# A change to a kernel

A Trainium2 kernel in raw Bass. Each change is traced through the code before it is run; then its result is given, and at the end why.

## The inputs

From the reference program:

~~~python
kernel_name = 'mk_recurrent_d1_jaxref_r8_0c49fc'
~~~

The reference program's inputs, by name, type and shape:

~~~text
L0_attn_x: float32 [2, 512, 512]
L0_attn_wq_a: float32 [192, 512]
L0_attn_q_norm_w: float32 [192]
L0_attn_wq_b: float32 [6144, 192]
L0_attn_wkv_a: float32 [128, 512]
L0_attn_kv_norm_w: float32 [64]
L0_attn_wkv_b: float32 [8192, 64]
L0_attn_wo: float32 [512, 4096]
L0_ffn_W_base: float32 [512, 512]
L0_ffn_b_base: float32 [512]
L0_ffn_W_router: float32 [8, 512]
L0_ffn_lora_A: float32 [8, 16, 512]
L0_ffn_lora_B: float32 [8, 512, 16]
~~~

## The kernel

This version passes the check below.

~~~python
import concourse.bass as bass
from concourse import mybir
from contextlib import ExitStack
f32 = mybir.dt.float32
f32r = mybir.dt.float32r
f16 = mybir.dt.float16
bf16 = mybir.dt.bfloat16
u32 = mybir.dt.uint32
ALU = mybir.AluOpType
ACT = mybir.ActivationFunctionType
AX = mybir.AxisListType
P = 128
B, S, D = 2, 512, 512
NT = B * S // P
KD = D // P
NH, NOPE, ROPE, VD = 32, 128, 64, 128
QL, KL = 192, 64
NE, R = 8, 16
EPS_LN, EPS_RMS = 1e-5, 1e-6
LORA_SCALE = 32.0 / 16.0
NQ = S // P
HP = 2
NP = NH // HP
GP = 2
NI = NP // GP
UPI = GP * B * HP
NU = NI * UPI
SPI = UPI * NQ
NN = NU * NQ
OPI = GP * B
NO = NI * OPI
C1 = QL + KL + ROPE + NE * R + NE
cQ, cC, cK, cH, cL = 0, QL, QL + KL, QL + KL + ROPE, QL + KL + ROPE + NE * R
PS = 1024.0
MASKED = -1e37
CONSTS = 13
wQ = 0
wR = wQ + HP * 256
wK = wR + 2 * HP * ROPE
WAF = wK + HP * KL
wV = 0
wO = wV + HP * KL
WMF = wO + HP * D
def fillers(it, s):
    pair, uu, qt = it * GP + s // 16, (s % 16) // 4, s % 4
    out = []
    if qt == 0 and UPI * it + s // 4 + 2 < NU:
        out.append(("q", UPI * it + s // 4 + 2))
    if uu == 0 and qt == 1 and pair + 1 < NP:
        out.append(("A", pair + 1))
    if s % 8 == 5 and OPI * it + s // 8 >= 1:
        out.append(("OT", OPI * it + s // 8 - 1))
    if s in (2, 3) and it == 0:
        out.append(("HT", s - 2))
    if s in OUT_STEPS:
        out.append(("out", NT * (it - 1) + OUT_STEPS.index(s)) if it else ("ffn", OUT_STEPS.index(s)))
    if s in M_STEPS:
        out.append(("M", GP * it + M_STEPS.index(s)))
    return out
OUT_STEPS = [6, 7, 10, 11, 14, 15, 18, 19]
M_STEPS = [22, 26]
LAG_A, LAG_D = 1, 1
START = [("A", 0), ("q", 0), ("q", 1)]
DRAIN = [("OT", NO - 1)] + [("out", NT * (NI - 1) + t) for t in range(NT)]
RING = {}
for _item in START + [i for it in range(NI) for s in range(SPI) for i in fillers(it, s)] + DRAIN:
    RING[_item] = len(RING)
ORDER = list(RING)
DR = {_item: _n + 1 for _n, _item in enumerate(i for i in ORDER if i[0] != "q")}
RPI = sum(len(fillers(1, s)) for s in range(SPI))
DPI = RPI - UPI
def W(it, value, rate):
    return value if isinstance(it, int) else it * rate + (value - rate)
def attention_kernel(nc, x, w1, wb, lbt, wp, qw, kvw, bb, cosq, sinq, cosk, sink, identd, maskd, identbd,
                     iotad, out):
    ctx = ExitStack()
    with ctx:
        def sb(name, shape, dt=f32):
            return ctx.enter_context(nc.sbuf_tensor(name, shape, dt))
        def sem(name):
            return ctx.enter_context(nc.semaphore(name))
        bank = [ctx.enter_context(nc.psum_tensor(f"bank{i}", [P, 512], f32)) for i in range(8)]
        sBank, tBank, oBank, rBank = bank[0:2], bank[2:4], bank[4:6], bank[6:8]
        ident = sb("ident", [P, P])
        identb = sb("identb", [P, P], bf16)
        mask = sb("mask", [P, P], bf16)
        CQ = sb("CQ", [P, S])
        SQ = sb("SQ", [P, S])
        CK = sb("CK", [P, NQ, ROPE])
        SK = sb("SK", [P, NQ, ROPE])
        qwb = sb("qwb", [P, QL])
        kvwb = sb("kvwb", [P, KL])
        kvcol = sb("kvcol", [P, 1])
        kvs = sb("kvs", [P, 1])
        bbb = sb("bbb", [P, D])
        iota = sb("iota", [P, NE])
        lbT = sb("lbT", [P, D])
        kTh, kTl = sb("kTh", [P, B * S], f32r), sb("kTl", [P, B * S], f32r)
        ch, cl = sb("ch", [P, NT, KL], f16), sb("cl", [P, NT, KL], f16)
        R1, R2, R3 = (sb(f"R{i}", [P, B * S], f32r) for i in (1, 2, 3))
        gate = sb("gate", [P, NT, D])
        Wbuf = sb("Wbuf", [P, 2 * (WAF + WMF)])
        WA = [Wbuf[:, i * WAF:(i + 1) * WAF] for i in range(2)]
        WM = [Wbuf[:, 2 * WAF + i * WMF:2 * WAF + (i + 1) * WMF] for i in range(2)]
        with ExitStack() as early:
            wbh, wbl = (early.enter_context(nc.sbuf_tensor(n, [P, KD, D], f32r)) for n in ("wbh", "wbl"))
        acc = sb("acc", [P, NT, D])
        xTh, xTl = sb("xTh", [P, KD, B * S], f32r), sb("xTl", [P, KD, B * S], f32r)
        hwT = sb("hwT", [P, NT, P])
        w1raw = Wbuf[:, 0:KD * C1].rearrange("p (k c) -> p k c", k=KD)
        wbraw = Wbuf[:, KD * D:2 * KD * D].rearrange("p (k c) -> p k c", k=KD)
        QWh = [sb(f"QWh{i}", [P, 2, HP, P], f32r) for i in range(2)]
        QWl = [sb(f"QWl{i}", [P, 2, HP, P], f32r) for i in range(2)]
        q32 = [sb(f"q32_{i}", [P, S]) for i in range(2)]
        qs = [sb(f"qs{i}", [P, S]) for i in range(2)]
        nmax = sb("nmax", [P, 8])
        sums = sb("sums", [P, 4, NQ * HP])
        rinv = sb("rinv", [P, 2, NQ * HP])
        s_x = [sem(f"x{t}") for t in range(NT)]
        s_const, s_w1d, s_wbd = sem("constants_loaded"), sem("w1_loaded"), sem("wb_loaded")
        s_wa = [sem(f"query_weights{i}_loaded") for i in range(2)]
        s_wm = [sem(f"merge_weights{i}_loaded") for i in range(2)]
        s_wh, s_wl = sem("weights_high"), sem("weights_low")
        s_dv, s_sq = sem("vector_chain"), sem("sqrt_done")
        s_rms = sem("rms_done")
        s_varq = sem("variance_ready")
        s_xn, s_xt, s_xh, s_xl = sem("xn_ready"), sem("xT_psum"), sem("xT_high"), sem("xT_low")
        s_pr, s_prc = sem("proj_psum"), sem("proj_copied")
        s_id, s_cf, s_qn, s_qd, s_kc, s_ch = (sem("identity_loaded"), sem("latents_normed"), sem("qn_ready"),
                                              sem("qn_doubled"), sem("kc_ready"), sem("latents_high"))
        s_ms = sem("mean_squares_ready")
        s_qk, s_qkh, s_qkl = sem("kcqn_psum"), sem("kcqn_high"), sem("kcqn_low")
        s_pool = sem("gpsimd_chain")
        s_ed, s_ex = sem("router_gap_ready"), sem("router_exp")
        s_hw, s_wt = sem("lora_hidden_ready"), sem("expert_weights_ready")
        s_sig, s_g = sem("sigmoid_ready"), sem("gate_ready")
        s_full, s_drained = sem("filler_psum"), sem("filler_drained")
        s_hi = sem("filler_high")
        s_wrh, s_wr = sem("rope_weights_high"), sem("rope_weights_split")
        s_sw = [sem(f"q_swapped{i}") for i in range(2)]
        s_qc, s_qv, s_qa, s_qh, s_ql = sem("q_copied"), sem("q_sin"), sem("q_roped"), sem("q_high"), sem("q_low")
        s_S, s_max, s_exp = sem("scores"), sem("row_max"), sem("row_exp")
        s_T, s_ph, s_pl = sem("probsT"), sem("probsT_high"), sem("probsT_low")
        s_PV, s_ri, s_o = sem("latent_out"), sem("row_sums_inverted"), sem("latent_out_normed")
        s_acc, s_acc0 = sem("acc_added"), sem("acc_zeroed")
        s_fin, s_fm, s_fx, s_xr, s_out = (sem("attn_out_final"), sem("gated"), sem("residual_added"),
                                          sem("x_reloaded"), sem("stored"))
        def unit_of(n):
            return n // NQ
        start_ctx = ExitStack()
        def st(name, shape, dt=f32):
            return start_ctx.enter_context(nc.sbuf_tensor(name, shape, dt))
        w1h, w1l = st("w1h", [P, KD, C1], f32r), st("w1l", [P, KD, C1], f32r)
        xin = [st(f"xin{i}", [P, D]) for i in range(4)]
        xn = [st(f"xn{i}", [P, D]) for i in range(2)]
        pr = st("pr", [P, NT, C1])
        qn = st("qn", [P, NT, 256])
        kc = st("kc", [P, NT, KL + ROPE])
        stats = st("stats", [P, NT, 6])
        mv = st("mv", [P, NT, 2])
        rstd = st("rstd", [P, NT])
        ms = st("ms", [P, NT, 2])
        cf = st("cf", [P, NT, KL])
        t2 = st("t2", [P, NT, ROPE])
        top = st("top", [P, NT, 8])
        topi = st("topi", [P, NT, 8], u32)
        idx = st("idx", [P, NT, 2])
        gap = st("gap", [P, NT])
        eg = st("eg", [P, NT])
        p12 = st("p12", [P, 2, NT])
        oh = st("oh", [P, 2, NT, NE])
        kvw_s = st("kvw_s", [P, KL])
        hw = st("hw", [P, NT, NE * R])
        start_ctx.close()
        qh = [sb(f"qh{i}", [P, S], f32r) for i in range(4)]
        ql = [sb(f"ql{i}", [P, S], f32r) for i in range(4)]
        Pr = [sb(f"probs{i}", [P, S]) for i in range(4)]
        Ph = [sb(f"probsTh{i}", [P, S], f16) for i in range(4)]
        Pl = [sb(f"probsTl{i}", [P, S], f16) for i in range(4)]
        osb = [sb(f"osb{i}", [P, NQ, P]) for i in range(2)]
        OTh, OTl = sb("OTh", [P, GP, B * S], f32r), sb("OTl", [P, GP, B * S], f32r)
        Mh, Ml = sb("Mh", [P, GP, D], f32r), sb("Ml", [P, GP, D], f32r)
        block = ctx.enter_context(nc.Block())
        x_t = x.rearrange("b (q p) d -> p (b q) d", p=P)
        out_t = out.rearrange("b (q p) d -> p (b q) d", p=P)
        xres = [Wbuf[:, t * D:(t + 1) * D] for t in range(NT)]
        @block.sync
        def _(sp):
            for t in range(NT):
                if t >= 4:
                    sp.wait_ge(s_xn, t - 3)
                sp.dma_start(xin[t % 4][:, :], x_t[:, t, :]).then_inc(s_x[t], 16)
                if t == 1:
                    sp.dma_start(w1raw, w1).then_inc(s_w1d, 16)
                if t == 3:
                    sp.dma_start(wbraw, wb).then_inc(s_wbd, 16)
            def load(it, p, pair, which):
                if which == 0:
                    sp.dma_start(WA[p % 2], wp[pair, :, 0:WAF]).then_inc(s_wa[p % 2], 16)
                else:
                    sp.dma_start(WM[p % 2], wp[pair, :, WAF:WAF + WMF]).then_inc(s_wm[p % 2], 16)
            sp.wait_ge(s_wl, 1)
            load(0, 0, 0, 0)
            load(0, 1, 1, 0)
            sp.wait_ge(s_wl, 2)
            load(0, 0, 0, 1)
            load(0, 1, 1, 1)
            sp.wait_ge(s_drained, DR["A", 0])
            sp.wait_ge(s_wr, 1)
            load(0, 2, 2, 0)
            def swap(it, u):
                i = u % 2
                sp.wait_ge(s_qc, W(it, u + 1, UPI))
                sp.dma_start(qs[i][KL:P:2, :], q32[i][KL + 1:P:2, :]).then_inc(s_sw[i], 16)
                sp.dma_start(qs[i][KL + 1:P:2, :], q32[i][KL:P:2, :]).then_inc(s_sw[i], 16)
            def step(it, k, s):
                for kind, p in fillers(k, s):
                    if kind == "q":
                        swap(it, p)
                for kind, p in fillers(k, s - 4) if s >= 4 else ():
                    if kind in ("A", "M") and p + 2 < NP:
                        sp.wait_ge(s_drained, W(it, DR[kind, p], DPI))
                        if kind == "A":
                            sp.wait_ge(s_wr, W(it, p + 1, GP))
                        nxt = p + 2 if isinstance(it, int) else sp.snap(it * GP + (p + 2 - GP * k))
                        load(it, p, nxt, 0 if kind == "A" else 1)
            swap(0, 0)
            swap(0, 1)
            for s in range(SPI):
                step(0, 0, s)
            with sp.Fori(1, NI - 2) as i:
                for s in range(SPI):
                    step(i, 1, s)
            for k in (NI - 2, NI - 1):
                for s in range(SPI):
                    step(k, k, s)
            sp.wait_ge(s_drained, DR["M", NP - 1])
            sp.dma_start(Wbuf[:, :].rearrange("p (t d) -> p t d", t=NT), x_t).then_inc(s_xr, 16)
            for t in range(NT):
                sp.wait_ge(s_fx, t + 1)
                sp.dma_start(out_t[:, t, :], acc[:, t, :]).then_inc(s_out, 16)
            sp.wait_ge(s_out, 16 * NT)
        @block.tensor
        def _(pe):
            pe.wait_ge(s_id, 16)
            three = ((0, 0), (0, 1), (1, 0))
            def x_transposes(t):
                pe.wait_ge(s_xn, t + 1)
                if t >= 2:
                    pe.wait_ge(s_xl, t - 1)
                for k in range(KD):
                    mm = pe.transpose(bank[t % 2][:, k * P:(k + 1) * P], xn[t % 2][:, k * P:(k + 1) * P], ident[:, :])
                mm.then_inc(s_xt, 1)
            def project(t):
                pe.wait_ge(s_xl, t + 1)
                if t == 0:
                    pe.wait_ge(s_wl, 1)
                if t >= 2:
                    pe.wait_ge(s_prc, t - 1)
                n, tok = 0, slice(t * P, (t + 1) * P)
                for k in range(KD):
                    for a, b in three:
                        mm = pe.matmul(bank[2 + t % 2][:, 0:C1], (xTh, xTl)[a][:, k, tok],
                                       (w1h, w1l)[b][:, k, :], start=(n == 0), stop=(n == 3 * KD - 1))
                        n += 1
                mm.then_inc(s_pr, 1)
            def key_query_transposes(t):
                if t % NQ == 0:
                    b = t // NQ
                    pe.wait_ge(s_kc, b + 1)
                    pe.wait_ge(s_qn, b + 1)
                    pe.wait_ge(s_qd, b + 1)
                if t >= 2:
                    pe.wait_ge(s_qkl, t - 1)
                for j, src in enumerate((kc[:, t, :], qn[:, t, 0:P], qn[:, t, P:2 * P])):
                    mm = pe.transpose(bank[4 + t % 2][:, j * P:(j + 1) * P], src, ident[:, :])
                mm.then_inc(s_qk, 1)
            x_transposes(0)
            for t in range(NT):
                if t + 1 < NT:
                    x_transposes(t + 1)
                project(t)
            def ring_slot(it, item):
                r = RING[item]
                if r >= 2:
                    kind, i = ORDER[r - 2]
                    if kind == "q":
                        pe.wait_ge(s_qc, W(it, i + 1, UPI))
                    else:
                        pe.wait_ge(s_drained, W(it, DR[kind, i], DPI))
                return rBank[r % 2]
            def absorb(it, p):
                dst = ring_slot(it, ("A", p))
                pe.wait_ge(s_wa[p % 2], W(it, 16 * (p // 2 + 1), 16 * GP // 2))
                w = WA[p % 2]
                for c in range(2):
                    for h in range(HP):
                        o = (c * HP + h) * KL
                        mm = pe.matmul(dst[:, o:o + KL], w[:, wQ + h * 256 + c * P:wQ + h * 256 + (c + 1) * P],
                                       w[:, wK + h * KL:wK + (h + 1) * KL], start=True, stop=True)
                mm.then_inc(s_full, 1)
            def query(it, u):
                p, b, h = u // 4, (u // 2) % 2, u % 2
                dst = ring_slot(it, ("q", u))
                if u % 4 == 0:
                    pe.wait_ge(s_drained, W(it, DR["A", p], DPI))
                    pe.wait_ge(s_wr, W(it, p + 1, GP))
                h_, l_ = QWh[p % 2], QWl[p % 2]
                cols = slice(b * S, (b + 1) * S)
                work = ((h_, 0, R1), (h_, 0, R2), (l_, 0, R1), (h_, 1, R3), (l_, 1, R3))
                for n, (w, c, r) in enumerate(work):
                    mm = pe.matmul(dst[:, :], w[:, c, h, :], r[:, cols], start=(n == 0), stop=(n == 4))
                mm.then_inc(s_full, 1)
            def merge(it, p):
                dst = ring_slot(it, ("M", p))
                pe.wait_ge(s_wm[p % 2], W(it, 16 * (p // 2 + 1), 16 * GP // 2))
                w = WM[p % 2]
                for h in range(HP):
                    mm = pe.matmul(dst[h * KL:(h + 1) * KL, :], w[:, wV + h * KL:wV + (h + 1) * KL],
                                   w[:, wO + h * D:wO + (h + 1) * D], start=True, stop=True)
                mm.then_inc(s_full, 1)
            def out_transposes(it, ob):
                dst = ring_slot(it, ("OT", ob))
                pe.wait_ge(s_o, W(it, ob + 1, OPI))
                for q in range(NQ):
                    mm = pe.transpose(dst[:, q * P:(q + 1) * P], osb[ob % 2][:, q, :], ident[:, :])
                mm.then_inc(s_full, 1)
            def out_project(it, ot):
                g, t = ot // NT, ot % NT
                dst = ring_slot(it, ("out", ot))
                if t == 0:
                    pe.wait_ge(s_drained, W(it, DR["OT", OPI * (g + 1) - 1], DPI))
                n = 0
                for j in range(GP):
                    for a, b in three:
                        mm = pe.matmul(dst[:, :], (OTh, OTl)[a][:, j, t * P:(t + 1) * P], (Mh, Ml)[b][:, j, :],
                                       start=(n == 0), stop=(n == 3 * GP - 1))
                        n += 1
                mm.then_inc(s_full, 1)
            def lora_transposes(it, g):
                dst = ring_slot(it, ("HT", g))
                pe.wait_ge(s_hw, 1)
                for j in range(4):
                    mm = pe.transpose(dst[:, j * P:(j + 1) * P], hw[:, 4 * g + j, :], ident[:, :])
                mm.then_inc(s_full, 1)
            def linear(it, t):
                dst = ring_slot(it, ("ffn", t))
                if t == 0:
                    pe.wait_ge(s_wl, 2)
                    pe.wait_ge(s_drained, DR["HT", 1])
                n, tok = 0, slice(t * P, (t + 1) * P)
                for k in range(KD):
                    for a, b in three:
                        pe.matmul(dst[:, :], (xTh, xTl)[a][:, k, tok], (wbh, wbl)[b][:, k, :],
                                  start=(n == 0), stop=False)
                        n += 1
                pe.matmul(dst[:, :], hwT[:, t, :], lbT[:, :], start=False, stop=True).then_inc(s_full, 1)
            fill = {"HT": lora_transposes, "ffn": linear, "A": absorb, "q": query, "M": merge, "OT": out_transposes, "out": out_project}
            def scores(it, n):
                u, qt = unit_of(n), n % NQ
                b = (u // 2) % 2
                if qt == 0:
                    pe.wait_ge(s_ql, W(it, u + 1, UPI))
                w = (qt + 1) * P
                dst = sBank[n % 2]
                for m, (a, k) in enumerate(((qh, kTh), (qh, kTl), (ql, kTh))):
                    pe.matmul(dst[:, 0:w], a[u % 4][:, qt * P:(qt + 1) * P], k[:, b * S:b * S + w],
                              start=(m == 0), stop=False)
                pe.matmul(dst[:, w - P:w], identb[:, :], mask[:, :], start=False, stop=True).then_inc(s_S, 1)
            def transposes(it, n):
                pe.wait_ge(s_exp, W(it, n + 1, SPI))
                if n >= 2:
                    pe.wait_ge(s_pl, W(it, n - 1, SPI))
                for k in range(n % NQ + 1):
                    mm = pe.transpose(tBank[n % 2][:, k * P:(k + 1) * P], Pr[n % 4][:, k * P:(k + 1) * P], ident[:, :])
                mm.then_inc(s_T, 1)
            def times_latents(it, n):
                u, qt = unit_of(n), n % NQ
                b, h, ob = (u // 2) % 2, u % 2, u // 2
                pe.wait_ge(s_pl, W(it, n + 1, SPI))
                if h == 0 and qt == 0 and ob >= 2:
                    pe.wait_ge(s_o, W(it, ob - 1, OPI))
                dst = oBank[ob % 2][:, (qt * HP + h) * KL:(qt * HP + h + 1) * KL]
                m, last = 0, 3 * (qt + 1) - 1
                for k in range(qt + 1):
                    for a, c in ((Ph, ch), (Ph, cl), (Pl, ch)):
                        mm = pe.matmul(dst, a[n % 4][:, k * P:(k + 1) * P], c[:, b * NQ + k, :],
                                       start=(m == 0), stop=(m == last))
                        m += 1
                mm.then_inc(s_PV, 1)
            for t in range(NQ):
                key_query_transposes(t)
            for kind, i in START:
                fill[kind](0, i)
            for t in range(NQ, NT):
                key_query_transposes(t)
            def step(it, k, s):
                n = SPI * k + s
                transposes(it, n)
                if n + 2 < NN:
                    scores(it, n + 2)
                for kind, i in fillers(k, s):
                    fill[kind](it, i)
                if n >= 2:
                    times_latents(it, n - 2)
            pe.wait_ge(s_xl, NT)
            pe.wait_ge(s_prc, NT)
            pe.wait_ge(s_qkl, NT)
            scores(0, 0)
            scores(0, 1)
            for s in range(SPI):
                step(0, 0, s)
            with pe.Fori(1, NI - 1) as i:
                for s in range(SPI):
                    step(i, 1, s)
            for s in range(SPI):
                step(NI - 1, NI - 1, s)
            times_latents(0, NN - 2)
            times_latents(0, NN - 1)
            for kind, i in DRAIN:
                fill[kind](0, i)
        @block.scalar
        def _(act):
            pairs = ((ident, identd), (identb, identbd), (mask, maskd), (CQ, cosq), (SQ, sinq), (CK, cosk),
                     (SK, sink), (iota, iotad), (lbT, lbt))
            for dst, src in pairs:
                act.dma_start(dst[:], src).then_inc(s_id if dst is ident else s_const, 16)
            act.dma_start(qwb[:, :], qw.partition_broadcast(P)).then_inc(s_const, 16)
            act.dma_start(kvwb[:, :], kvw.partition_broadcast(P)).then_inc(s_const, 16)
            act.dma_start(bbb[:, :], bb.partition_broadcast(P)).then_inc(s_const, 16)
            for h in range(HP):
                act.dma_start(kvcol[h * KL:(h + 1) * KL, :], kvw.rearrange("(c a) -> c a", a=1)).then_inc(s_const, 16)
            def high_x(t):
                act.wait_ge(s_xt, t + 1)
                act.activation(xTh[:, :, t * P:(t + 1) * P], bank[t % 2][:, :].rearrange("p (k t) -> p k t", k=KD),
                               ACT.Copy).then_inc(s_xh, 1)
            def copy_projection(t):
                act.wait_ge(s_pr, t + 1)
                act.activation(pr[:, t, :], bank[2 + t % 2][:, 0:C1], ACT.Copy).then_inc(s_prc, 1)
            def root(t):
                act.wait_ge(s_varq, t + 1)
                act.activation(rstd[:, t:t + 1], mv[:, t, 1:2], ACT.Sqrt).then_inc(s_sq, 1)
            root(0)
            act.wait_ge(s_w1d, 16)
            act.activation(w1h[:, :, :], w1raw, ACT.Copy).then_inc(s_wh, 1)
            root(1)
            high_x(0)
            act.wait_ge(s_wbd, 16)
            act.activation(wbh[:, :, :], wbraw, ACT.Copy).then_inc(s_wh, 1)
            def copies(b):
                ts = slice(b * NQ, (b + 1) * NQ)
                act.wait_ge(s_cf, b + 1)
                act.activation(ch[:, ts, :], cf[:, ts, :], ACT.Copy).then_inc(s_ch, 1)
                act.wait_ge(s_qn, b + 1)
                act.activation(qn[:, ts, QL:256], qn[:, ts, P:QL], ACT.Copy).then_inc(s_qd, 1)
            for t in range(NT):
                if t + 2 < NT:
                    root(t + 2)
                if t + 1 < NT:
                    high_x(t + 1)
                copy_projection(t)
                if t == NT - 3:
                    copies(0)
                if t % NQ == NQ - 1:
                    b = t // NQ
                    act.wait_ge(s_ms, b + 1)
                    act.activation(ms[:, b * NQ:(b + 1) * NQ, :], ms[:, b * NQ:(b + 1) * NQ, :], ACT.Sqrt)\
                       .then_inc(s_rms, 1)
            def high_kq(t):
                act.wait_ge(s_qk, t + 1)
                src = bank[4 + t % 2]
                for j, dst in enumerate((kTh, R1, R3)):
                    c = act.activation(dst[:, t * P:(t + 1) * P], src[:, j * P:(j + 1) * P], ACT.Copy)
                c.then_inc(s_qkh, 1)
            def high(it, item):
                kind, i = item
                r = RING[item]
                src = rBank[r % 2]
                if kind == "A":
                    act.wait_ge(s_full, W(it, r + 1, RPI))
                    act.activation(QWh[i % 2][:, :, :, 0:KL], src[:, 0:4 * KL].rearrange("p (c h k) -> p c h k", c=2, h=2),
                                   ACT.Copy).then_inc(s_hi, 1)
                    act.activation(QWh[i % 2][:, :, :, KL:P],
                                   WA[i % 2][:, wR:wR + 4 * ROPE].rearrange("p (c h k) -> p c h k", c=2, h=2),
                                   ACT.Copy).then_inc(s_wrh, 1)
                if kind == "q":
                    act.wait_ge(s_full, W(it, r + 1, RPI))
                    if i >= 2:
                        act.wait_ge(s_ql, W(it, i - 1, UPI))
                    act.activation(q32[i % 2][:, :], src[:, :], ACT.Copy).then_inc(s_qc, 1)
                if kind == "M":
                    act.wait_ge(s_full, W(it, r + 1, RPI))
                    act.activation(Mh[:, i % GP, :], src[:, :], ACT.Identity, scale=kvs[:, 0:1]).then_inc(s_hi, 1)
                if kind == "OT":
                    act.wait_ge(s_full, W(it, r + 1, RPI))
                    act.activation(OTh[:, (i // B) % GP, (i % B) * S:(i % B + 1) * S], src[:, :], ACT.Copy).then_inc(s_hi, 1)
            def high_query(it, u):
                act.wait_ge(s_qa, W(it, u + 1, UPI))
                if u >= 4:
                    act.wait_ge(s_S, W(it, NQ * (u - 3), SPI))
                act.activation(qh[u % 4][:, :], q32[u % 2][:, :], ACT.Copy).then_inc(s_qh, 1)
            def exps(it, n):
                u, qt = unit_of(n), n % NQ
                w = (qt + 1) * P
                act.wait_ge(s_max, W(it, n + 1, SPI))
                act.activation(Pr[n % 4][:, 0:w], sBank[n % 2][:, 0:w], ACT.Exp, bias=nmax[:, n % 8:n % 8 + 1],
                               scale=1.0, accum_out=sums[:, (u // 2) % 4, qt * HP + u % 2:qt * HP + u % 2 + 1])\
                   .then_inc(s_exp, 1)
            def high_probs(it, n):
                w = (n % NQ + 1) * P
                act.wait_ge(s_T, W(it, n + 1, SPI))
                if n >= 4:
                    act.wait_ge(s_PV, W(it, n - 3, SPI))
                act.activation(Ph[n % 4][:, 0:w], tBank[n % 2][:, 0:w], ACT.Copy, scale=PS).then_inc(s_ph, 1)
            for t in range(NQ):
                high_kq(t)
            high(0, ("A", 0))
            copies(1)
            high(0, ("q", 0))
            high_query(0, 0)
            for t in range(NQ, NT):
                high_kq(t)
            high(0, ("q", 1))
            high_query(0, 1)
            act.wait_ge(s_ed, 1)
            act.activation(eg[:, :], gap[:, :], ACT.Exp).then_inc(s_ex, 1)
            def step(it, k, s):
                n = SPI * k + s
                high_probs(it, n)
                for item in fillers(k, s - 1) if s else ():
                    if item[0] != "q":
                        high(it, item)
                if n + 2 < NN:
                    exps(it, n + 2)
                for item in fillers(k, s):
                    if item[0] == "q":
                        high(it, item)
                if s % 4 == 3 and UPI * k + s // 4 + 2 < NU:
                    high_query(it, UPI * k + s // 4 + 2)
            act.wait_ge(s_hw, 1)
            exps(0, 0)
            exps(0, 1)
            for s in range(SPI):
                step(0, 0, s)
            with act.Fori(1, NI - 1) as i:
                for s in range(SPI):
                    step(i, 1, s)
            for s in range(SPI):
                step(NI - 1, NI - 1, s)
            high(0, DRAIN[0])
            for t in range(NT):
                if t >= 4:
                    act.wait_ge(s_g, t - 3)
                act.activation(Pr[t % 4][:, :], gate[:, t, :], ACT.Sigmoid).then_inc(s_sig, 1)
        @block.gpsimd
        def _(pool):
            chain = [0]
            def link(ins):
                chain[0] += 1
                ins.then_inc(s_pool, 1)
                pool.wait_ge(s_pool, chain[0])
            pool.wait_ge(s_wh, 1)
            pool.tensor_tensor(w1l[:, :, :], w1raw,
                               w1h[:, :, :].bitcast(f32), ALU.subtract).then_inc(s_wl, 1)
            pool.wait_ge(s_wh, 2)
            pool.tensor_tensor(wbl[:, :, :], wbraw,
                               wbh[:, :, :].bitcast(f32), ALU.subtract).then_inc(s_wl, 1)
            def rope_weights(it, p):
                pool.wait_ge(s_wrh, W(it, p + 1, GP))
                raw = WA[p % 2][:, wR:wR + 4 * ROPE].rearrange("p (c h k) -> p c h k", c=2, h=2)
                hi, lo = QWh[p % 2][:, :, :, KL:P], QWl[p % 2][:, :, :, KL:P]
                pool.tensor_tensor(lo, raw, hi.bitcast(f32), ALU.subtract).then_inc(s_wr, 1)
            def rope(it, u):
                i = u % 2
                if u >= 1:
                    pool.wait_ge(s_ql, W(it, u, UPI))
                if u % 4 == 2 and u // 4 + 1 < NP or u == 0:
                    pool.wait_ge(s_wr, W(it, (u + 2) // 4 + 1, GP))
                if u == 2:
                    pool.wait_ge(s_hw, 1)
                pool.wait_ge(s_sw[i], W(it, 32 * (u // 2 + 1), 32 * UPI // 2))
                pool.tensor_tensor(q32[i][KL:P, :], q32[i][KL:P, :], CQ[KL:P, :], ALU.mult)
                pool.tensor_tensor(qs[i][KL:P, :], qs[i][KL:P, :], SQ[KL:P, :], ALU.mult).then_inc(s_qv, 1)
                pool.wait_ge(s_qv, W(it, u + 1, UPI))
                pool.tensor_tensor(q32[i][KL:P, :], q32[i][KL:P, :], qs[i][KL:P, :], ALU.add).then_inc(s_qa, 1)
                pool.wait_ge(s_qh, W(it, u + 1, UPI))
                pool.tensor_tensor(ql[u % 4][:, :], q32[i][:, :], qh[u % 4][:, :].bitcast(f32), ALU.subtract)\
                    .then_inc(s_ql, 1)
            def keys(b):
                ts = slice(b * NQ, (b + 1) * NQ)
                pool.wait_ge(s_prc, (b + 1) * NQ)
                xk = pr[:, ts, cK:cK + ROPE]
                xe = xk.rearrange("p t (j a) -> p t j a", a=2)
                se = SK[:, :, :].rearrange("p t (j a) -> p t j a", a=2)
                te = t2[:, ts, :].rearrange("p t (j a) -> p t j a", a=2)
                pool.tensor_tensor(kc[:, ts, KL:], xk, CK[:, :, :], ALU.mult)
                pool.tensor_tensor(te[:, :, :, 0], xe[:, :, :, 1], se[:, :, :, 0], ALU.mult)
                link(pool.tensor_tensor(te[:, :, :, 1], xe[:, :, :, 0], se[:, :, :, 1], ALU.mult))
                pool.tensor_tensor(kc[:, ts, KL:], kc[:, ts, KL:], t2[:, ts, :], ALU.add)
                pool.wait_ge(s_cf, b + 1)
                pool.tensor_tensor(kc[:, ts, 0:KL], cf[:, ts, :], kvw_s[:, :].unsqueeze(1).to_broadcast([P, NQ, KL]),
                                   ALU.mult).then_inc(s_kc, 1)
                pool.wait_ge(s_ch, b + 1)
                link(pool.tensor_tensor(cl[:, ts, :], cf[:, ts, :], ch[:, ts, :], ALU.subtract))
            pool.wait_ge(s_const, 16 * CONSTS)
            link(pool.tensor_scalar(kvw_s[:, :], kvwb[:, :], float(NOPE + ROPE) ** -0.5, 1.0, ALU.mult, ALU.mult))
            keys(0)
            keys(1)
            rope_weights(0, 0)
            rope(0, 0)
            rope(0, 1)
            pool.wait_ge(s_wt, 1)
            pool.tensor_tensor(hw[:, :, :].rearrange("p t (e r) -> p (t e) r", e=NE),
                               pr[:, :, cH:cH + NE * R].rearrange("p t (e r) -> p t e r", e=NE),
                               oh[:, 0, :, :].unsqueeze(3).to_broadcast([P, NT, NE, R]), ALU.mult).then_inc(s_hw, 1)
            def step(it, k, s):
                for kind, i in fillers(k, s):
                    if kind == "A":
                        rope_weights(it, i)
                for kind, i in fillers(k, s - 1) if s else ():
                    if kind == "q":
                        rope(it, i)
            for s in range(SPI):
                step(0, 0, s)
            pool.wait_ge(s_full, RING["ffn", NT - 1] + 1)
            pool.memset(acc[:, :, :], 0.0).then_inc(s_acc0, 1)
            with pool.Fori(1, NI - 1) as i:
                for s in range(SPI):
                    step(i, 1, s)
            for s in range(SPI):
                step(NI - 1, NI - 1, s)
            for t in range(NT):
                pool.wait_ge(s_sig, t + 1)
                pool.tensor_tensor(gate[:, t, :], gate[:, t, :], Pr[t % 4][:, :], ALU.mult).then_inc(s_g, 1)
            for t in range(NT):
                if t == 0:
                    pool.wait_ge(s_xr, 16)
                pool.wait_ge(s_fm, t + 1)
                pool.tensor_tensor(acc[:, t, :], acc[:, t, :], xres[t], ALU.add).then_inc(s_fx, 1)
        @block.vector
        def _(dve):
            chain = [0]
            def link(ins):
                chain[0] += 1
                ins.then_inc(s_dv, 1)
                dve.wait_ge(s_dv, chain[0])
            def variance(t):
                dve.wait_ge(s_x[t], 16)
                link(dve.bn_stats(stats[:, t, :], xin[t % 4][:, :]))
                link(dve.bn_aggr(mv[:, t, :], stats[:, t, :]))
                dve.tensor_scalar(mv[:, t, 1:2], mv[:, t, 1:2], EPS_LN, None, ALU.add).then_inc(s_varq, 1)
            def normalise(t):
                dve.wait_ge(s_sq, t + 1)
                link(dve.reciprocal(rstd[:, t:t + 1], rstd[:, t:t + 1]))
                if t >= 2:
                    dve.wait_ge(s_xt, t - 1)
                dve.tensor_scalar(xn[t % 2][:, :], xin[t % 4][:, :], mv[:, t, 0:1], rstd[:, t:t + 1],
                                  ALU.subtract, ALU.mult).then_inc(s_xn, 1)
            def low_x(t):
                dve.wait_ge(s_xh, t + 1)
                tok = slice(t * P, (t + 1) * P)
                dve.tensor_tensor(xTl[:, :, tok], bank[t % 2][:, :].rearrange("p (k t) -> p k t", k=KD),
                                  xTh[:, :, tok].bitcast(f32), ALU.subtract).then_inc(s_xl, 1)
            def squares(t):
                dve.wait_ge(s_prc, t + 1)
                dve.tensor_tensor_reduce(qn[:, t, 0:QL], pr[:, t, cQ:cQ + QL], pr[:, t, cQ:cQ + QL], 1.0 / QL, EPS_RMS,
                                         ALU.mult, ALU.add, ms[:, t, 0:1])
                ins = dve.tensor_tensor_reduce(cf[:, t, :], pr[:, t, cC:cC + KL], pr[:, t, cC:cC + KL], 1.0 / KL, EPS_RMS,
                                               ALU.mult, ALU.add, ms[:, t, 1:2])
                if t % NQ == NQ - 1:
                    ins.then_inc(s_ms, 1)
            def latents(b):
                ts = slice(b * NQ, (b + 1) * NQ)
                dve.wait_ge(s_rms, b + 1)
                link(dve.reciprocal(ms[:, ts, :], ms[:, ts, :]))
                for t in range(b * NQ, (b + 1) * NQ):
                    ins = dve.tensor_scalar(cf[:, t, :], pr[:, t, cC:cC + KL], ms[:, t, 1:2], None, ALU.mult)
                ins.then_inc(s_cf, 1)
                for t in range(b * NQ, (b + 1) * NQ):
                    ins = dve.scalar_tensor_tensor(out=qn[:, t, 0:QL], in0=pr[:, t, cQ:cQ + QL], scalar=ms[:, t, 0:1],
                                                   in1=qwb[:, :], op0=ALU.mult, op1=ALU.mult)
                ins.then_inc(s_qn, 1)
            variance(0)
            variance(1)
            normalise(0)
            variance(2)
            normalise(1)
            low_x(0)
            for t in range(NT):
                if t + 3 < NT:
                    variance(t + 3)
                if t + 2 < NT:
                    normalise(t + 2)
                if t + 1 < NT:
                    low_x(t + 1)
                squares(t)
                if t == 0:
                    dve.wait_ge(s_const, 16 * CONSTS)
                    dve.tensor_scalar(kvs[:, :], kvcol[:, :], 1.0 / PS, None, ALU.mult)
                if t == NT - 3:
                    latents(0)
            def low_kq(t):
                dve.wait_ge(s_qkh, t + 1)
                src = bank[4 + t % 2]
                c = slice(t * P, (t + 1) * P)
                dve.tensor_tensor(kTl[:, c], src[:, 0:P], kTh[:, c].bitcast(f32), ALU.subtract)
                dve.tensor_tensor(R2[:, c], src[:, P:2 * P], R1[:, c].bitcast(f32), ALU.subtract)
                dve.tensor_tensor(R3[KL:P, c], src[KL:P, 2 * P:3 * P], R3[KL:P, c].bitcast(f32), ALU.subtract)\
                   .then_inc(s_qkl, 1)
            def drain(it, item):
                kind, i = item
                r = RING[item]
                src = rBank[r % 2]
                if kind == "A":
                    dve.wait_ge(s_hi, W(it, HI[item] + 1, HPI))
                    dst = QWh[i % 2][:, :, :, 0:KL]
                    dve.tensor_tensor(QWl[i % 2][:, :, :, 0:KL], src[:, 0:4 * KL].rearrange("p (c h k) -> p c h k", c=2, h=2),
                                      dst.bitcast(f32), ALU.subtract).then_inc(s_drained, 1)
                if kind == "M":
                    dve.wait_ge(s_hi, W(it, HI[item] + 1, HPI))
                    dve.scalar_tensor_tensor(out=Ml[:, i % GP, :], in0=src[:, :], scalar=kvs[:, 0:1],
                                             in1=Mh[:, i % GP, :].bitcast(f32), op0=ALU.mult, op1=ALU.subtract)\
                       .then_inc(s_drained, 1)
                if kind == "OT":
                    dve.wait_ge(s_hi, W(it, HI[item] + 1, HPI))
                    j, c = (i // B) % GP, slice((i % B) * S, (i % B + 1) * S)
                    dve.tensor_tensor(OTl[:, j, c], src[:, :], OTh[:, j, c].bitcast(f32), ALU.subtract)\
                       .then_inc(s_drained, 1)
                if kind == "HT":
                    dve.wait_ge(s_full, r + 1)
                    dve.tensor_copy(hwT[:, 4 * i:4 * i + 4, :], src[:, :].rearrange("p (t c) -> p t c", t=4))\
                       .then_inc(s_drained, 1)
                if kind == "ffn":
                    dve.wait_ge(s_full, r + 1)
                    dve.tensor_tensor(gate[:, i, :], src[:, :], bbb[:, :], ALU.add).then_inc(s_drained, 1)
                if kind == "out":
                    t = i % NT
                    dve.wait_ge(s_full, W(it, r + 1, RPI))
                    if i == 0 or not isinstance(it, int):
                        dve.wait_ge(s_acc0, 1)
                    ins = dve.tensor_tensor(acc[:, t, :], acc[:, t, :], src[:, :], ALU.add)
                    ins.then_inc(s_drained, 1)
                    if i >= NT * (NI - 1):
                        dve.wait_ge(s_drained, DR[item])
                        dve.wait_ge(s_g, t + 1)
                        dve.tensor_tensor(acc[:, t, :], acc[:, t, :], gate[:, t, :], ALU.mult).then_inc(s_fm, 1)
            for t in range(NQ):
                low_kq(t)
            drain(0, START[0])
            latents(1)
            for item in START[1:]:
                drain(0, item)
            for t in range(NQ, NT):
                low_kq(t)
            for t in range(NT):
                ins = dve.max(top[:, t, :], pr[:, t, cL:cL + NE])
            link(ins)
            dve.tensor_tensor(gap[:, :], top[:, :, 1], top[:, :, 0], ALU.subtract).then_inc(s_ed, 1)
            for t in range(NT):
                ins = dve.max_index(topi[:, t, :], top[:, t, :], pr[:, t, cL:cL + NE])
            link(ins)
            link(dve.tensor_copy(idx[:, :, :], topi[:, :, 0:2]))
            row = iota[:, :].unsqueeze(1).to_broadcast([P, NT, NE])
            for j in range(2):
                dve.tensor_tensor(oh[:, j, :, :], row, idx[:, :, j:j + 1].to_broadcast([P, NT, NE]), ALU.is_equal)
            dve.wait_ge(s_ex, 1)
            link(dve.tensor_scalar(p12[:, 1, :], eg[:, :], 1.0, 1.0 / LORA_SCALE, ALU.add, ALU.mult))
            link(dve.reciprocal(p12[:, 0, :], p12[:, 1, :]))
            link(dve.tensor_tensor(p12[:, 1, :], eg[:, :], p12[:, 0, :], ALU.mult))
            for j in range(2):
                ins = dve.tensor_tensor(oh[:, j, :, :], oh[:, j, :, :],
                                        p12[:, j, :].unsqueeze(2).to_broadcast([P, NT, NE]), ALU.mult)
            link(ins)
            dve.tensor_tensor(oh[:, 0, :, :], oh[:, 0, :, :], oh[:, 1, :, :], ALU.add).then_inc(s_wt, 1)
            def row_max(it, n):
                w = (n % NQ + 1) * P
                dve.wait_ge(s_S, W(it, n + 1, SPI))
                dve.tensor_reduce(nmax[:, n % 8:n % 8 + 1], sBank[n % 2][:, 0:w], AX.X, ALU.max, negate=True)\
                   .then_inc(s_max, 1)
            def low_probs(it, n):
                w = (n % NQ + 1) * P
                dve.wait_ge(s_ph, W(it, n + 1, SPI))
                dve.scalar_tensor_tensor(out=Pl[n % 4][:, 0:w], in0=tBank[n % 2][:, 0:w], scalar=PS,
                                         in1=Ph[n % 4][:, 0:w], op0=ALU.mult, op1=ALU.subtract).then_inc(s_pl, 1)
            def normalise_block(it, ob):
                dve.wait_ge(s_PV, W(it, NQ * HP * (ob + 1), SPI))
                dve.reciprocal(rinv[:, ob % 2, :], sums[:, ob % 4, :]).then_inc(s_ri, 1)
                dve.wait_ge(s_ri, W(it, ob + 1, OPI))
                dve.tensor_tensor(osb[ob % 2][:, :, :].rearrange("p q (h c) -> p (q h) c", h=HP),
                                  oBank[ob % 2][:, :].rearrange("p (m c) -> p m c", c=KL),
                                  rinv[:, ob % 2, :].unsqueeze(2).to_broadcast([P, NQ * HP, KL]), ALU.mult)\
                   .then_inc(s_o, 1)
            def step(it, k, s):
                n = SPI * k + s
                if n + 2 < NN:
                    row_max(it, n + 2)
                for item in fillers(k, s - LAG_D) if s >= LAG_D else ():
                    drain(it, item)
                low_probs(it, n)
                if s % 8 == 3 and n > 8:
                    normalise_block(it, OPI * k + s // 8 - 1)
            row_max(0, 0)
            row_max(0, 1)
            for s in range(SPI):
                step(0, 0, s)
            with dve.Fori(1, NI - 1) as i:
                for s in range(SPI):
                    step(i, 1, s)
            for s in range(SPI):
                step(NI - 1, NI - 1, s)
            normalise_block(0, NO - 1)
            for item in DRAIN:
                drain(0, item)
HI = {}
for _item in RING:
    if _item[0] in ("A", "M", "OT"):
        HI[_item] = len(HI)
HPI = 2 * GP + OPI
_OUTS = [((B, S, D), "float32")]
def _tables():
    import numpy as np
    freqs = (1.0 / 10000.0 ** (np.arange(0, ROPE, 2, dtype=np.float32) / np.float32(ROPE))).astype(np.float32)
    ang = np.outer(np.arange(S, dtype=np.float32), freqs).astype(np.float32)
    cos, sin = np.cos(ang).astype(np.float32), np.sin(ang).astype(np.float32)
    c2 = np.repeat(cos, 2, axis=1)
    s2 = np.stack([-sin, sin], axis=-1).reshape(S, ROPE)
    scale = np.float32(float(NOPE + ROPE) ** -0.5)
    cosq = np.concatenate([np.ones((KL, S), np.float32), c2.T], axis=0)
    sinq = np.concatenate([np.zeros((KL, S), np.float32), s2.T], axis=0)
    cosk = (c2 * scale).reshape(NQ, P, ROPE).transpose(1, 0, 2)
    sink = (s2 * scale).reshape(NQ, P, ROPE).transpose(1, 0, 2)
    mask = np.triu(np.full((P, P), MASKED, np.float32), 1)
    return cosq, sinq, cosk, sink, np.eye(P, dtype=np.float32), mask, np.tile(np.arange(NE, dtype=np.float32), (P, 1))
def kernel(**inputs):
    import numpy as np
    import ml_dtypes
    import concourse.bacc as _bacc
    from concourse.bass_utils import run_bass_kernel_spmd as _run
    a = {k.replace("L0_attn_", "").replace("L0_ffn_", ""): np.asarray(v) for k, v in inputs.items()}
    def by_rows(w):
        return w.reshape(KD, P, -1).transpose(1, 0, 2)
    w1 = by_rows(np.concatenate([a["wq_a"].T, a["wkv_a"].T, a["lora_A"].reshape(NE * R, D).T, a["W_router"].T], axis=1))
    wb = by_rows(a["W_base"].T)
    lbt = a["lora_B"].transpose(0, 2, 1).reshape(NE * R, D)
    wqb = a["wq_b"].reshape(NP, HP, NOPE + ROPE, QL)
    nope = wqb[:, :, :NOPE, :].transpose(0, 2, 1, 3)
    nope = np.concatenate([nope, nope[..., P:QL]], axis=-1).reshape(NP, P, HP * 256)
    rope = wqb[:, :, NOPE:, :].transpose(0, 3, 1, 2)
    rope = np.stack([rope[:, 0:P], np.concatenate([rope[:, P:QL], rope[:, P:QL]], axis=1)], axis=2)
    rope = rope.reshape(NP, P, 2 * HP * ROPE)
    wkv = a["wkv_b"].reshape(NP, HP, 2, P, KL).transpose(0, 3, 2, 1, 4).reshape(NP, P, 2 * HP * KL)
    wo = a["wo"].T.reshape(NP, HP, VD, D).transpose(0, 2, 1, 3).reshape(NP, P, HP * D)
    wp = np.concatenate([nope, rope, wkv, wo], axis=-1)
    cosq, sinq, cosk, sink, ident, mask, iota = _tables()
    arrays_in = [a["x"], w1, wb, lbt, wp, a["q_norm_w"], a["kv_norm_w"], a["b_base"], cosq, sinq, cosk, sink,
                 ident, mask.astype(ml_dtypes.bfloat16), ident.astype(ml_dtypes.bfloat16), iota]
    names = ["x", "w1", "wb", "lbt", "wp", "qw", "kvw", "bb", "cosq", "sinq", "cosk", "sink", "ident", "mask",
             "identb", "iota"]
    nc = _bacc.Bacc("TRN2", target_bir_lowering=False, num_devices=1)
    arrays, args = {}, []
    for name, v in zip(names, arrays_in):
        v = np.ascontiguousarray(v)
        arrays[f"in_{name}"] = v
        args.append(nc.dram_tensor(f"in_{name}", v.shape, mybir.dt.from_np(v.dtype), kind="ExternalInput").ap())
    args.append(nc.dram_tensor("out_0", _OUTS[0][0], f32, kind="ExternalOutput").ap())
    attention_kernel(nc, *args)
    r = _run(nc, [arrays], core_ids=[0])
    return r.results[0]["out_0"]
~~~

## The check

Each version is built for the chip and then run in the instruction-level simulator with its race detector on. The run must end, and the outputs must be finite and agree with the reference within bounds. A version can fail by a data race, a semaphore race, a deadlock, NaN or inf, wrong values, a read of memory that it has not written, or a refusal by the build. The simulator fills memory that was never written with NaN and refuses most reads of bytes that still belong to an earlier tile. The race detector takes semaphore waits and drains, with what follows from them, as order. Queue order serves between TensorE's matmuls and transposes, except in the row-tile case below; on another engine it does not order a compute instruction's write after an earlier compute instruction's read, whatever the distance. It also counts as data races, when nothing orders them, two engines on one PSUM bank and 32-partition quadrant, reads included; two matmuls from different row tiles of one tiling mode into one bank and quadrant; and two Pool instructions in which different Q7 cores both read or both write the same 16 partitions, the cores being counted from each operand's start partition. A wait on an engine's compute instruction covers its earlier compute instructions. Most reads of SBUF or PSUM bytes last written under another tensor's name are refused, padding included.

## Change 1, to the kernel above

~~~diff
--- before.py
+++ after.py
@@ -44,9 +44,9 @@
 def fillers(it, s):
     pair, uu, qt = it * GP + s // 16, (s % 16) // 4, s % 4
     out = []
-    if qt == 0 and UPI * it + s // 4 + 2 < NU:
-        out.append(("q", UPI * it + s // 4 + 2))
-    if uu == 0 and qt == 1 and pair + 1 < NP:
+    if qt == 2 and UPI * it + s // 4 + 3 < NU:
+        out.append(("q", UPI * it + s // 4 + 3))
+    if uu == 0 and qt == 3 and pair + 1 < NP:
         out.append(("A", pair + 1))
     if s % 8 == 5 and OPI * it + s // 8 >= 1:
         out.append(("OT", OPI * it + s // 8 - 1))
@@ -57,10 +57,10 @@
     if s in M_STEPS:
         out.append(("M", GP * it + M_STEPS.index(s)))
     return out
-OUT_STEPS = [6, 7, 10, 11, 14, 15, 18, 19]
-M_STEPS = [22, 26]
+OUT_STEPS = [7, 8, 11, 12, 15, 16, 17, 20]
+M_STEPS = [24, 28]
 LAG_A, LAG_D = 1, 1
-START = [("A", 0), ("q", 0), ("q", 1)]
+START = [("A", 0), ("q", 0), ("q", 1), ("q", 2)]
 DRAIN = [("OT", NO - 1)] + [("out", NT * (NI - 1) + t) for t in range(NT)]
 RING = {}
 for _item in START + [i for it in range(NI) for s in range(SPI) for i in fillers(it, s)] + DRAIN:
@@ -226,6 +226,7 @@
                         load(it, p, nxt, 0 if kind == "A" else 1)
             swap(0, 0)
             swap(0, 1)
+            swap(0, 2)
             for s in range(SPI):
                 step(0, 0, s)
             with sp.Fori(1, NI - 2) as i:
@@ -521,6 +522,7 @@
             for t in range(NQ, NT):
                 high_kq(t)
             high(0, ("q", 1))
+            high(0, ("q", 2))
             high_query(0, 1)
             act.wait_ge(s_ed, 1)
             act.activation(eg[:, :], gap[:, :], ACT.Exp).then_inc(s_ex, 1)
@@ -574,8 +576,8 @@
                 i = u % 2
                 if u >= 1:
                     pool.wait_ge(s_ql, W(it, u, UPI))
-                if u % 4 == 2 and u // 4 + 1 < NP or u == 0:
-                    pool.wait_ge(s_wr, W(it, (u + 2) // 4 + 1, GP))
+                if u % 4 == 3 and u // 4 + 1 < NP or u == 0:
+                    pool.wait_ge(s_wr, W(it, (u + 1) // 4 + 1, GP))
                 if u == 2:
                     pool.wait_ge(s_hw, 1)
                 pool.wait_ge(s_sw[i], W(it, 32 * (u // 2 + 1), 32 * UPI // 2))
@@ -613,6 +615,7 @@
             pool.tensor_tensor(hw[:, :, :].rearrange("p t (e r) -> p (t e) r", e=NE),
                                pr[:, :, cH:cH + NE * R].rearrange("p t (e r) -> p t e r", e=NE),
                                oh[:, 0, :, :].unsqueeze(3).to_broadcast([P, NT, NE, R]), ALU.mult).then_inc(s_hw, 1)
+            rope(0, 2)
             def step(it, k, s):
                 for kind, i in fillers(k, s):
                     if kind == "A":
~~~

### Trace

1. Hunks in order.
 - `fillers`: q moves from `qt == 0` with offset 2 to `qt == 2` with offset 3; A moves from `qt == 1` to `qt == 3`. This alters RING, DR and the rBank slots.
 - `OUT_STEPS` becomes [7, 8, 11, 12, 15, 16, 17, 20], `M_STEPS` becomes [24, 28], and `START` gains ("q", 2).
 - sync: `swap(0, 2)` is added (q32[0], qs[0], s_sw[0]).
 - scalar: `high(0, ("q", 2))` goes before `high_query(0, 1)` (q32[0], s_qc).
 - gpsimd `rope`: the s_wr wait moves from u%4==2 to u%4==3.
 - gpsimd: `rope(0, 2)` is added after the hw multiply.

2. Ring at the start. RING now gives A0=0, q0=1, q1=2, q2=3. `ring_slot` for q2 uses rBank[1] and waits for ORDER[1], which is q0: `pe.wait_ge(s_qc, 1)`. Scalar's `high(0, ("q", 0))` supplies that after A0 and `copies(1)`. `copies(1)` needs s_cf 2 and s_qn 2 from `latents(1)`, which DVE issues after `drain(0, START[0])`. No cycle here.

3. Does q2 have its operands? In `query`, u=2 gives `p, b, h = u // 4, (u // 2) % 2, u % 2` = 0, 1, 0. So `cols = slice(b * S, (b + 1) * S)` is 512:1024, and the five matmuls read R1, R2 and R3 there. The START loop on TensorE, `for kind, i in START: fill[kind](0, i)`, stands between `key_query_transposes` for t=0..3 and the loop `for t in range(NQ, NT)`.
 Columns 512:1024 of R1 and R3 are written by `high_kq(t)` for t=4..7, and those of R2 and of the lower half of R3 by `low_kq(t)` for the same t. `high_kq(4)` begins with `act.wait_ge(s_qk, t + 1)`, that is s_qk >= 5. The fifth s_qk increment comes from `key_query_transposes(4)`, which TensorE issues after query 2.
 So on every schedule the matmuls of q2 precede the writers of their moving operand. In the kernel before the change, the only queries in START were q0 and q1 (both b=0, columns 0:512), and q2 ran in step 0 after `pe.wait_ge(s_qkl, NT)`.

4. Are those bytes written by anyone earlier? R1, R2 and R3 are allocated by `sb` before the `early` stack and are never released, so no other tensor shares their space. No memset touches them. The only writers are `high_kq` and `low_kq`. The read at q2 meets memory never written, which the simulator holds as NaN.

5. Could this be counted as a race instead? The later writes of `high_kq(4)` wait for s_qk 5, set by a TensorE instruction after the five matmuls; a wait on an engine's compute instruction covers its earlier compute instructions. The Trainium skill's TensorE page says that matmuls start and complete in program order. `low_kq(4)` follows through s_qkh. Read and write are ordered, in the wrong direction. It is an unwritten read, not a race.

6. Scalar's new order. `high(0, ("q", 2))` waits s_full 4 and, as i >= 2, s_ql >= 1. `rope(0, 0)` gives s_ql 1 after s_qh 1 from `high_query(0, 0)`, issued earlier on scalar. Its s_wr wait is (0+1)//4+1 = 1, met by `rope_weights(0, 0)`. q32[0] is overwritten only after ql[0] was formed from it. `high_query(0, 1)` then follows, and `rope(0, 1)` gets s_qh 2. This closes.

7. `swap(0, 2)` waits s_qc 3 and rewrites qs[0]. Its previous reader, `rope(0, 0)`, is covered because the third s_qc increment waited for s_ql 1. `rope(0, 2)` waits s_sw[0] >= 64, s_ql 2, s_hw 1 and s_qh 3. `high_query(0, 2)` comes at s=3, where `s // 4 + 2` = 2. Until then scalar needs q3 at s=2 with s_ql >= 2, from `rope(0, 1)`. This closes.

8. Pool steady order. A1 at s=3 makes `rope_weights(1)` wait s_wrh 2, produced by scalar at s=4; `rope(3)` follows at the same Pool step and waits s_wr (3+1)//4+1 = 2, already issued. q4 at s=6 waits A1 drained (DVE, s=4) and s_ql >= 3, from `rope(0, 2)`. Scores for u=2 come at s=6, after s_ql 3. This closes.

9. Out and OT spacing. Out t=0..3 run at s=7, 8, 11, 12, before OT at s=13 rewrites token columns 0:512; t=4..7 run at 15, 16, 17, 20, before OT at s=21 rewrites 512:1024. M at 24 and 28 rewrites Mh after the last out at 20. Scalar's copies wait s_full of a later ring item, so earlier out matmuls are covered. The lag of one still fits for every drained item, since the latest is OT at s=29.

10. Ring size. Iteration 0 has 8 q, 2 A, 3 OT, 2 HT, 8 ffn and 2 M, 25 items; START adds 4, so iteration 1 starts at r=29. A middle iteration has 8+2+4+8+2 = 24, even, so the rBank parity is constant, and RPI=24, DPI=16 agree.

11. Does the merge reload still fit? The sync queue uses `fillers(k, s - 4) if s >= 4`, so with s up to 31 it sees items up to step 27. M at 24 is seen at s=28, but M at 28 would need s=32, which no step reaches. Formerly 26 was seen at s=30.
 So WM[1] is loaded once, by `load(0, 1, 1, 1)`, and s_wm[1] stays at 16. `merge` for p=3 in iteration 1 waits `16 * (p // 2 + 1)` = 32. TensorE would stop there for ever. This second fault is also certain if execution gets that far.

12. Order of the faults. The read of step 3 happens in the start phase, before any `step`; the blocked merge is in iteration 1 at s=28. The unwritten read is met first on every schedule. Its NaN would flow through q32[0] into qh and the scores if nothing refused it, so a NaN report is the near alternative, and a hang the next if neither stops the run. The forecast is failure by reading R1, R2 and R3 columns 512:1024 before they are written.

Verdict before the run: it reads memory that it has not written, or goes out of bounds (chance of passing: 2 in 100).

### Result

The version read memory that it had not written, or went out of bounds.

~~~text
RuntimeError: Attempt to read data for sbuf tensor R1 (id: 24) accessed memory that's uninitialized
~~~

## Trying a fix

Step 3 found this: the R1 of the message is the moving operand of query 2, whose columns 512:1024 are unwritten. Query 2 must follow `pe.wait_ge(s_qkl, NT)`. Step 11's missing reload needs mending too: `M_STEPS` 28 becomes 27, the last step the reload loop sees.

~~~diff
--- before.py
+++ after.py
@@ -59,5 +59,5 @@
     return out
 OUT_STEPS = [7, 8, 11, 12, 15, 16, 17, 20]
-M_STEPS = [24, 28]
+M_STEPS = [24, 27]
 LAG_A, LAG_D = 1, 1
 START = [("A", 0), ("q", 0), ("q", 1), ("q", 2)]
@@ -392,5 +392,5 @@
             for t in range(NQ):
                 key_query_transposes(t)
-            for kind, i in START:
+            for kind, i in START[:3]:
                 fill[kind](0, i)
             for t in range(NQ, NT):
@@ -408,4 +408,5 @@
             pe.wait_ge(s_prc, NT)
             pe.wait_ge(s_qkl, NT)
+            fill["q"](0, 2)
             scores(0, 0)
             scores(0, 1)
~~~

The eighth `s_qkl` increment follows all writers of R1, R2 and R3, and scalar reaches `high(0, ("q", 2))` only after `high_kq(7)`, so no cycle forms. Ring order stays the same, M at 27 still falls between q at 26 and OT at 29, and its reload is issued at step 31. The remaining risk is `rope` for q at 30, which now finishes across the loop boundary; its counts close on paper. A pass is likely. Chance of passing: 86 in 100.

The patched version passed the check.

The run confirms that the two repairs together pass; it was not run on a chip. The patch cures the unwritten read: q2 now follows the writers of its columns, and the ring order is unchanged. It gives up issuing q2 ahead of the transposes for t=4..7, and the second M step goes to 27 instead of 28. No run tested either repair alone; the `M_STEPS` line does not bear on the read of R1, which comes in the start phase.

## Why change 1 failed

A version can fail the check when it reads memory that it has not written, and the message shows the simulator refusing such a read. Here the order comes from the code: the writers wait on a TensorE instruction queued behind the reader, so no schedule could save it.

A chip would be harmed too: query 2 would be computed from whatever SBUF held in those columns of R1, R2 and R3, which can give wrong scores for that unit (not run).

The trace in hindsight. Step 3 decided the case; step 4 showed that no earlier writer exists, and step 5 excluded a race. The message settles the doubt left in step 12 between a refused read and a later NaN.

Step 11's second fault stands on recount, but no run shows that hang, because the read stopped the run first. The patched version does not have it: the M of s=27 is seen at s=31, the last step.

To carry over. When a work item is moved earlier, compute which bytes its index selects, and check that it still waits for their writers and that those writers do not wait on instructions queued behind it. When filler steps move later, check that every lagged lookup such as `fillers(k, s - 4)` still reaches the last one.
